# Row-max pipeline of the attention phase: the vector engine's join and three-way bf16 split of the maxima, and the place of the transposed-maximum tile in the tile stream

A Trainium2 kernel in raw Bass, reviewed for correctness before it was run.

## The reference

~~~python
import numpy as np
import jax
import jax.numpy as jnp
def _softmax(x, axis=-1):
    return jax.nn.softmax(x, axis=axis)
def _gelu(x):
    return jax.nn.gelu(x, approximate=True)
def _silu(x):
    return jax.nn.silu(x)
def _sigmoid(x):
    return jax.nn.sigmoid(x)
def _layernorm(x, axis=-1, eps=1e-05):
    m = jnp.mean(x, axis=axis, keepdims=True)
    v = jnp.var(x, axis=axis, keepdims=True)
    return (x - m) / jnp.sqrt(v + eps)
def _scatter_add(tgt, idx, src, axis=0):
    return tgt.at[idx].add(src)
def _segment_sum(src, seg, n):
    return jax.ops.segment_sum(src, seg, n)
kernel_name = 'mk_seq_postln_d1_jaxref_r8_3449e5'
def setup_inputs(seed: int=0):
    np.random.seed(seed)
    _w = jnp.asarray
    def _L0_attn_setup():
        import jax, jax.numpy as jnp
        import numpy as np
        import math
        N_EMBD = 256
        N_HEAD = 16
        RATIO_KV = 4
        N_HEAD_KV = N_HEAD // RATIO_KV
        HEAD_DIM = N_EMBD // N_HEAD
        def alibi_slopes(n_heads):
            def pow2_slopes(n):
                start = 2 ** (-2 ** (-(math.log2(n) - 3)))
                return [start * start ** i for i in range(n)]
            if math.log2(n_heads).is_integer():
                return jnp.array(pow2_slopes(n_heads), dtype=jnp.float32)
            cp2 = 2 ** math.floor(math.log2(n_heads))
            base = pow2_slopes(cp2)
            if n_heads <= 2 * cp2:
                s = base + base[0::2]
            else:
                s = base + base[0::2] + base[1::2]
            return jnp.array(s[:n_heads], dtype=jnp.float32)
        key = jax.random.key(seed)
        ks = jax.random.split(key, 5)
        B, T = (4, 256)
        scale = 1.0 / math.sqrt(N_EMBD)
        x = jax.random.normal(ks[0], (B, T, N_EMBD), dtype=jnp.float32)
        Wq = jax.random.normal(ks[1], (N_EMBD, N_EMBD), dtype=jnp.float32) * scale
        Wk = jax.random.normal(ks[2], (N_EMBD, N_HEAD_KV * HEAD_DIM), dtype=jnp.float32) * scale
        Wv = jax.random.normal(ks[3], (N_EMBD, N_HEAD_KV * HEAD_DIM), dtype=jnp.float32) * scale
        Wo = jax.random.normal(ks[4], (N_EMBD, N_EMBD), dtype=jnp.float32) * scale
        return {'x': x, 'Wq': Wq, 'Wk': Wk, 'Wv': Wv, 'Wo': Wo}
    _L0_attn_in = _L0_attn_setup()
    def _L0_ffn_setup():
        import jax, jax.numpy as jnp
        import numpy as np
        E, H, I = (8, 256, 512)
        TOP_K = 1
        B, S = (1, 256)
        key = jax.random.key(seed)
        ks = jax.random.split(key, 7)
        std = 0.02
        return {'hidden_states': jax.random.normal(ks[0], (B, S, H), dtype=jnp.float32), 'router_w': jax.random.normal(ks[1], (E, H), dtype=jnp.float32) * std, 'gate_up_proj': jax.random.normal(ks[2], (E, H, 2 * I), dtype=jnp.float32) * std, 'down_proj': jax.random.normal(ks[3], (E, I, H), dtype=jnp.float32) * std, 'shared_gate_w': jax.random.normal(ks[4], (H, I), dtype=jnp.float32) * std, 'shared_up_w': jax.random.normal(ks[5], (H, I), dtype=jnp.float32) * std, 'shared_down_w': jax.random.normal(ks[6], (I, H), dtype=jnp.float32) * std}
    _L0_ffn_in = _L0_ffn_setup()
    _d = {'L0_attn_x': _L0_attn_in['x'], 'L0_attn_Wq': _L0_attn_in['Wq'], 'L0_attn_Wk': _L0_attn_in['Wk'], 'L0_attn_Wv': _L0_attn_in['Wv'], 'L0_attn_Wo': _L0_attn_in['Wo'], 'L0_ffn_router_w': _L0_ffn_in['router_w'], 'L0_ffn_gate_up_proj': _L0_ffn_in['gate_up_proj'], 'L0_ffn_down_proj': _L0_ffn_in['down_proj'], 'L0_ffn_shared_gate_w': _L0_ffn_in['shared_gate_w'], 'L0_ffn_shared_up_w': _L0_ffn_in['shared_up_w'], 'L0_ffn_shared_down_w': _L0_ffn_in['shared_down_w']}
    _x0 = _d['L0_attn_x']
    _d['L0_attn_x'] = jax.random.normal(jax.random.fold_in(jax.random.key(seed), 1), (2, 1024, 256), dtype=_x0.dtype)
    del _x0
    return _d
def reference(L0_attn_x, L0_attn_Wq, L0_attn_Wk, L0_attn_Wv, L0_attn_Wo, L0_ffn_router_w, L0_ffn_gate_up_proj, L0_ffn_down_proj, L0_ffn_shared_gate_w, L0_ffn_shared_up_w, L0_ffn_shared_down_w):
    def _L0_attn_ref(x, Wq, Wk, Wv, Wo):
        import jax, jax.numpy as jnp
        import numpy as np
        import math
        N_EMBD = 256
        N_HEAD = 16
        RATIO_KV = 4
        N_HEAD_KV = N_HEAD // RATIO_KV
        HEAD_DIM = N_EMBD // N_HEAD
        def alibi_slopes(n_heads):
            def pow2_slopes(n):
                start = 2 ** (-2 ** (-(math.log2(n) - 3)))
                return [start * start ** i for i in range(n)]
            if math.log2(n_heads).is_integer():
                return jnp.array(pow2_slopes(n_heads), dtype=jnp.float32)
            cp2 = 2 ** math.floor(math.log2(n_heads))
            base = pow2_slopes(cp2)
            if n_heads <= 2 * cp2:
                s = base + base[0::2]
            else:
                s = base + base[0::2] + base[1::2]
            return jnp.array(s[:n_heads], dtype=jnp.float32)
        B, T, C = x.shape
        rep = N_HEAD // N_HEAD_KV
        q = (x @ Wq).reshape(B, T, N_HEAD, HEAD_DIM).transpose(0, 2, 1, 3)
        k = (x @ Wk).reshape(B, T, N_HEAD_KV, HEAD_DIM).transpose(0, 2, 1, 3)
        v = (x @ Wv).reshape(B, T, N_HEAD_KV, HEAD_DIM).transpose(0, 2, 1, 3)
        k = jnp.repeat(k, rep, axis=1)
        v = jnp.repeat(v, rep, axis=1)
        scale = 1.0 / math.sqrt(HEAD_DIM)
        att = jnp.einsum('bhqd,bhkd->bhqk', q, k) * scale
        slopes = alibi_slopes(N_HEAD)
        pos = jnp.arange(T)
        rel = pos[None, :] - pos[:, None]
        alibi = slopes[:, None, None] * rel[None, :, :].astype(jnp.float32)
        alibi = jnp.repeat(alibi, rep, axis=0)[:N_HEAD]
        att = att + alibi[None]
        causal = jnp.triu(jnp.full((T, T), -jnp.inf, dtype=jnp.float32), k=1)
        att = att + causal[None, None]
        att = jax.nn.softmax(att.astype(jnp.float32), axis=-1).astype(q.dtype)
        y = jnp.einsum('bhqk,bhkd->bhqd', att, v)
        y = y.transpose(0, 2, 1, 3).reshape(B, T, C)
        return y @ Wo
    def _L0_ffn_ref(hidden_states, router_w, gate_up_proj, down_proj, shared_gate_w, shared_up_w, shared_down_w):
        import jax, jax.numpy as jnp
        import numpy as np
        E, H, I = (8, 256, 512)
        TOP_K = 1
        B, S = (1, 256)
        orig_shape = hidden_states.shape
        x = hidden_states.reshape(-1, H)
        T = x.shape[0]
        logits = x @ router_w.T
        top_vals, top_idx = jax.lax.top_k(logits, TOP_K)
        scores = jnp.full_like(logits, -jnp.inf)
        scores = scores.at[jnp.arange(T)[:, None], top_idx].set(top_vals)
        scores = jax.nn.sigmoid(scores.astype(jnp.float32)).astype(logits.dtype)
        xr = x[None, :, :] * scores.T[:, :, None]
        gate_up = jnp.einsum('eth,ehf->etf', xr, gate_up_proj)
        gate, up = jnp.split(gate_up, 2, axis=-1)
        routed = jnp.einsum('etf,efh->eth', up * jax.nn.silu(gate), down_proj)
        routed_sum = routed.sum(axis=0)
        shared = jax.nn.silu(x @ shared_gate_w) * (x @ shared_up_w) @ shared_down_w
        return (shared + routed_sum).reshape(orig_shape)
    x = L0_attn_x
    x = _layernorm(x + _L0_attn_ref(x, L0_attn_Wq, L0_attn_Wk, L0_attn_Wv, L0_attn_Wo), axis=-1)
    x = _layernorm(x + _L0_ffn_ref(x, L0_ffn_router_w, L0_ffn_gate_up_proj, L0_ffn_down_proj, L0_ffn_shared_gate_w, L0_ffn_shared_up_w, L0_ffn_shared_down_w), axis=-1)
    return x
_drawn_inputs = setup_inputs
def setup_inputs(seed=0):
    import zlib
    import numpy as np
    out = dict(_drawn_inputs(seed))
    spreads = {}
    factors = {'L0_ffn_router_w': 6.582,
     'L0_ffn_gate_up_proj': 6.186,
     'L0_ffn_down_proj': 6.175,
     'L0_ffn_shared_gate_w': 8.0,
     'L0_ffn_shared_up_w': 8.0,
     'L0_ffn_shared_down_w': 8.0}
    for name, (base, spread) in spreads.items():
        noise = np.random.default_rng([zlib.crc32(name.encode()), seed]).standard_normal(out[name].shape)
        drawn = base * np.exp(spread * noise) if base else spread * noise
        out[name] = jnp.asarray(drawn.astype(out[name].dtype))
    for name, factor in factors.items():
        out[name] = (out[name] * factor).astype(out[name].dtype)
    return out
~~~

## The kernel before

This version passed the check below.

Parts that the change does not touch are left out, as marked.

~~~python
import concourse.bass as bass
from concourse import mybir
from contextlib import ExitStack
F32 = mybir.dt.float32
BF16 = mybir.dt.bfloat16
I32 = mybir.dt.int32
ALU = mybir.AluOpType
ACT = mybir.ActivationFunctionType
AX = mybir.AxisListType
P = 128
B, T, C = 2, 1024, 256
NTOK = B * T
NH, NG, D = 16, 4, 16
HG = NH // NG
NU = B * NG
E, H, I = 8, 256, 512
KC = C // P
NT = NTOK // P
CH = 512
NCH = NTOK // CH
TPC = CH // P
FC = I // P
NQ = T // P
M_ROWS, AL_ROWS = 3, 4
ROW0 = M_ROWS + AL_ROWS
Q_PART = (0, 0, 0, 1, 1, 2)
K_PART = (0, 1, 2, 0, 1, 0)
K_RUNS = ((0, 3), (3, 2), (5, 1))
TH0 = ROW0 + D * len(Q_PART)
SUBS = 32
TH = NQ * (P // SUBS - 1)
KROWS = TH0 + TH
assert KROWS <= P
SCALE = float(D) ** -0.5
EPS = 1e-5
MT = NTOK // P + E - 1
NZ = 4
VW = D + 1
VP = 32
STEP = 3
LOOPS = (NU - 2) // STEP
assert LOOPS * STEP == NU - 2
CF_ID, CF_SEL, CF_IOTA, CF_LE, CF_THR = 0, 128, 256, 264, 328
CF_J = CF_THR + NT
CF_TOK = CF_J + MT
CF_N = CF_TOK + NT
CB_ID, CB_TRI, CB_ONE = 0, 128, 256
CB_N = 384
def row_max_tiles():
    beside = []
    for qi in range(1, NQ):
        w = min(qi, 4) * P
        per = 4 * P // w if w != 3 * P else 1
        beside += [(qi, h, per, 0, w, LEFT) for h in range(0, HG, per)]
        if qi > 4:
            w = (qi - 4) * P
            per = 4 * P // w if w != 3 * P else 1
            beside += [(qi, h, per, 4 * P, w, RIGHT) for h in range(0, HG, per)]
    tiles, n = [], len(beside) - 1
    for qi in range(NQ):
        tiles.append((qi, 0, HG, qi * P, P, DIAG))
        tiles += beside[n * qi // NQ:n * (qi + 1) // NQ]
    return tiles + beside[n:]
def prob_group(s):
    tiles = []
    for j in range(4):
        if s <= j:
            tiles.append((j, 0, j, s, s == 0, s == j))
        else:
            qi, i, at = NQ - 1 - j, s - j - 1, NQ - 2 - 2 * j
            kb = i if i < at else qi if i == at else i - 1
            tiles.append((j, 1, qi, kb, i == 0, s == GROUPS - 1))
    return sorted(tiles, key=lambda tile: tile[2] != tile[3])
def first_tiles(n):
    lots, i = len(JOBS) - FIRST_A, n - FIRST_A
    return range(i * (NA - 1) // lots, (i + 1) * (NA - 1) // lots)
LEFT, RIGHT, DIAG = range(3)
JOBS = [(c, k) for c in (0, 1) for k in (0, 2)] + [(0, 1), (1, 1)] + [(c, k) for c in (2, 3) for k in (0, 2)] + [
    (2, 1), (3, 1)]
NJ = len(JOBS)
UNIT0_JOBS = 4
FIRST_A = 8
LEAD, AHEAD = 4, 18
BEHIND, ND = 4, 2
A_TILES = row_max_tiles()
NA = len(A_TILES) + 1
BESIDE = NA - 1 - NQ
LEAD_BESIDE = sum(tile[5] != DIAG for tile in A_TILES[:LEAD])
GROUPS = 9
SB = 3
LONG, SHORT = "SMSMSMWMSM", "SMSMSMWMS"
ORDER = (SHORT, LONG) * 4 + ("SMSMSMWS",)
assert GROUPS % STEP == 0 and sum(o.count("M") for o in ORDER) == NA
def max_index(u, t, last=False):
    if t == NA - 1:
        return u * NA + NA - 1 if last else (u + 1) * NA + LEAD - 1
    if isinstance(u, int) and u == 0:
        return t
    return u * NA + (t - 1 if t < LEAD else t)
def max_stream(u):
    own = [(u, t) for t in range(NA - 1)]
    if u == 0:
        return own
    return own[:LEAD] + [(u - 1, NA - 1)] + own[LEAD:] + ([(u, NA - 1)] if u == NU - 1 else [])
def is_diag(t):
    return t < NA - 1 and A_TILES[t][5] == DIAG
def reduce_order(u):
    own, late = max_stream(u), []
    out = []
    for at, (v, t) in enumerate(own):
        if is_diag(t):
            late.append((at + BEHIND, (v, t)))
        else:
            out.append((v, t))
        while late and late[0][0] <= at:
            out.append(late.pop(0)[1])
    assert not late
    return out
FREED_BY_ACT = [is_diag(t) for u in range(NU) for _, t in max_stream(u)]
def freed(i):
    n = sum(FREED_BY_ACT[:i + 1])
    return i + 1 - n, n
def layer(nc, x_d, xT_d, wq_d, wk_d, wv_d, wo_d, rt_d, gu_d, dn_d, sg_d, su_d, sd_d, cf_d, cb_d, al_d, one_d, zero_d, thq_d, thk_d,
          out_d):
    with ExitStack() as ctx:
        def sb(name, shape, dt=F32):
            return ctx.enter_context(nc.sbuf_tensor(name, shape, dt))
        def sem(name):
            return ctx.enter_context(nc.semaphore(name))
        qparts_d = nc.dram_tensor("qparts", [3, NU * HG * D, T], BF16, kind="Internal").ap()
        kparts_d = nc.dram_tensor("kparts", [3, NU * D, T], BF16, kind="Internal").ap()
        yT_d = nc.dram_tensor("yT", [2, 4, VP, B * NH, P], F32, kind="Internal").ap()
        rden_d = nc.dram_tensor("rden", [B, 2, 4, NH, P], F32, kind="Internal").ap()
        xs_d = nc.dram_tensor("xs", [MT * P, C + 1], F32, kind="Internal").ap()
        acc_d = nc.dram_tensor("acc", [NTOK + NZ, C], F32, kind="Internal").ap()
        ps = ctx.enter_context(nc.psum_tensor("ps", [P, 8, 512], F32))
        wgu = sb("wgu", [P, E * KC * 2 * I])
        qk_or_dn = sb("qk_or_dn", [P, E * FC * H])
        qk16 = qk_or_dn[:, :].bitcast(BF16)
        Q6 = [qk16[:, i * HG * T:(i + 1) * HG * T].rearrange("p (h t) -> p h t", h=HG) for i in range(STEP)]
        k_at = STEP * HG * T
        K6 = [qk16[:, k_at + i * T:k_at + (i + 1) * T] for i in range(STEP)]
        wdn = qk_or_dn
        wsg = sb("wsg", [P, KC, I])
        wsu = sb("wsu", [P, KC, I])
        wsd = sb("wsd", [P, FC, H])
        x_all = sb("x_all", [P, NT, C])
        probs = sb("probs", [P, 3 * 4, 512])
        pr2 = probs[:, :, :].rearrange("p a b -> p (a b)")
        xTc = pr2[:, 0:NCH * KC * CH].rearrange("p (c k t) -> p c k t", c=NCH, k=KC)
        x1T = pr2[:, 0:KC * NTOK].rearrange("p (k t) -> p k t", k=KC)
        rows = sb("rows", [P, NT, C + 1])
        V_all = sb("V_all", [P, NU, NQ, VW])
        Vs = sb("Vs", [P, STEP, NQ, VP])
        yU = sb("yU", [P, 2, 512])
        wq = yU[:, 0, :].rearrange("p (k n) -> p k n", k=KC)
        wkv = yU[:, 1, 0:KC * P].rearrange("p (k n) -> p k n", k=KC)
        wo = sb("wo", [P, KC, C])
        rt = sb("rt", [P, KC, E])
        cf = sb("cf", [P, CF_N])
        cb = sb("cb", [P, CB_N], BF16)
        tmp = sb("tmp", [P, 4096 + 2 * (C + 1)])
        t16 = tmp[:, 0:3 * 3 * CH // 2].bitcast(BF16)
        parts0 = [t16[:, r * 3 * CH:(r + 1) * 3 * CH].rearrange("p (a t) -> p a t", a=3) for r in range(3)]
        vT = tmp[NG * D:P, 3840:3840 + CH]
# ... lines 166 to 180 left out
        dg = [sb(f"dg{i}", [P, HG * P])[:, :] for i in range(ND)]
        mrest = sb("mrest", [P, HG * NQ])
        mparts = sb("mparts", [P, 3, HG * NQ], BF16)
        mrow = sb("mrow", [3 * HG * NQ, P], BF16)
        credit = sb("credit", [1, 8])
# ... lines 186 to 191 left out
        eq = sb("eq", [P, NT, E])
        mxd, mxs = eq[:, 0:HG, :], eq[:, HG:2 * HG, :]
        first = sb("first", [P, NT])
        oh = sb("oh", [P, NT, E])
# ... lines 196 to 214 left out
        def hidden_part(c, f):
            return hT0 if f == 0 and c % 2 else hT[:, f, :]
        id16 = cb[:, CB_ID:CB_ID + P]
        tri = cb[:, CB_TRI:CB_TRI + P]
# ... lines 219 to 227 left out
        s_vinit, s_vs = sem("s_vinit"), sem("s_vs")
        s_aps, s_amax, s_split, s_mparts, s_mrow = (
            sem(n) for n in ("s_aps", "s_amax", "s_split", "s_mparts", "s_mrow"))
        s_dcopy, s_dcut, s_dmax = (sem(n) for n in ("s_dcopy", "s_dcut", "s_dmax"))
        s_st, s_exp, s_mask, s_pv, s_yev = (sem(n) for n in ("s_st", "s_exp", "s_mask", "s_pv", "s_yev"))
# ... lines 233 to 250 left out
        S_QK = 16 * (2 + len(Q_PART) + len(K_RUNS))
        def a_bank(u, t):
            if u == 0 and t < NA - 1:
                return t % 3
            return (0, 1, 7)[max_index(u, t, u == NU - 1) % 3]
        def turn_count(u, last=False):
            return NU * BESIDE + NU if last else (u + 1) * BESIDE + u + 1 + LEAD_BESIDE
        block = ctx.enter_context(nc.Block())
        @block.sync
        def _(sp):
# ... lines 261 to 270 left out
            def load_unit_q(u, i):
                for s, part in enumerate(Q_PART):
                    r = ROW0 + s * D
                    sp.dma_start(Q6[i][r:r + D, :, :], qparts_d[part, bass.ds(u * HG * D, HG * D), :]
                                 .rearrange("(h d) t -> d h t", h=HG)).then_inc(s_qk[i], 16)
            def load_unit_k(u, i):
# ... lines 277 to 309 left out
            def step(u, k, last=False, more=True):
# ... lines 311 to 314 left out
                if not last:
                    max_rows(u + 1, (k + 1) % STEP, isinstance(u, int) and u == NU - 2)
                store_y(u, 1)
            def load_x(c):
# ... lines 319 to 334 left out
            for n in range(NJ):
# ... lines 336 to 338 left out
                if k < 2:
                    r, m, dst = b * NH * D + k * P, P, qparts_d
                else:
                    r, m, dst = b * NG * D, NG * D, kparts_d
                sp.dma_start(dst[:, r:r + m, col:col + CH].rearrange("a r t -> r a t"),
# ... lines 344 to 403 left out
        def _(pe):
            pe.wait_ge(s_wq, 16)
            def job(n):
# ... lines 407 to 412 left out
                for kc in range(KC):
                    w = wq[:, kc, k * P:(k + 1) * P] if k < 2 else wkv[:, kc, :]
                    mm = pe.matmul(ps[:, 4 + n % 4, :], w, xTc[:, c, kc, :], start=kc == 0, stop=kc == KC - 1)
                mm.then_inc(s_prj, 1)
# ... lines 417 to 424 left out
            def max_tile(u, k, t):
                bank = a_bank(u, t)
                i = max_index(u, t, u == NU - 1)
                if i >= 3:
                    beside, diag = freed(i - 3)
                    if FREED_BY_ACT[i - 3]:
                        pe.wait_ge(s_dcopy, diag)
                    else:
                        pe.wait_ge(s_amax, beside)
                if t == NA - 1:
                    pe.wait_ge(s_mparts, u + 1)
                    pe.transpose(ps[0:3 * HG * NQ, bank, 0:P // 2].bitcast(BF16),
                                 mparts[:, :, :].rearrange("p a b -> p (a b)"), id16).then_inc(s_aps, 1)
                    return
                qi, h0, nh, k0, w, _ = A_TILES[t]
# ... lines 440 to 443 left out
            def score(u, s, p):
                k, i = u % STEP, u * (4 * GROUPS) + 4 * s + p
                _, _, qi, kb, _, _ = prob_group(s)[p]
                if s == 0 and p == 0:
                    pe.wait_ge(s_mrow, u * 48 + 48)
                    pe.wait_ge(s_vs, u + 1)
# ... lines 450 to 469 left out
            def step(u):
                todo = max_stream(u + 1)[AHEAD:] if u + 1 < NU else []
                if u + 2 < NU:
                    todo += max_stream(u + 2)[:AHEAD]
                for s in range(1, GROUPS + 1):
                    at = 0
                    for c in ORDER[s - 1]:
                        if c == "M":
                            some(todo, 1)
                        elif c == "W":
                            weigh(u, s - 1)
                        elif s < GROUPS or u + 1 < NU:
                            score(u + s // GROUPS, s % GROUPS, at)
                            at += 1
                assert not todo
            for n in range(NJ):
                if n == 1:
                    pe.wait_ge(s_w0, 16 * 4)
                job(n)
                if n and JOBS[n - 1][1] == 2:
                    values(JOBS[n - 1][0])
                if n == FIRST_A + 1:
# ... lines 492 to 496 left out
            for t in first_tiles(NJ - 1):
                max_tile(0, 0, t)
            some(max_stream(1)[:AHEAD], AHEAD)
            for p in range(4):
                score(0, 0, p)
# ... lines 502 to 508 left out
            def project(c):
                pe.wait_ge(s_yn, c + 1)
                for t in range(TPC):
                    n = c * TPC + t
                    at = TPC - 1 - t if c % 2 else t
                    if n >= 2:
                        pe.wait_ge(s_res, n - 1)
# ... lines 516 to 590 left out
            for c in range(NCH):
                if c + 1 < NCH:
                    gate_up(FC * (c + 1))
                    gate_up(FC * (c + 1) + 1)
                else:
                    pe.wait_ge(s_slot, 1)
                    rows_T(0)
# ... lines 598 to 644 left out
        def _(act):
# ... lines 646 to 654 left out
            def copy_diag(u, t, bank):
                n = NQ * u + A_TILES[t][0]
                act.wait_ge(s_aps, max_index(u, t) + 1)
                if A_TILES[t][0] >= ND or not (isinstance(u, int) and u == 0):
                    act.wait_ge(s_dmax, n - (ND - 1))
                act.activation(dg[A_TILES[t][0] % ND], ps[:, bank, :], ACT.Copy).then_inc(s_dcopy, 1)
            later_loads = [(x_all[:], x_d, s_x), (wo[:], wo_d, s_wo), (rt[:], rt_d, s_wo), (wsg[:], sg_d, s_wsh),
                           (wsu[:], su_d, s_wsh), (wsd[:], sd_d, s_wsh)]
            for n in range(NJ):
                c, k = JOBS[n]
                m = P if k < 2 else NG * D
                act.wait_ge(s_prj, n + 1)
                if n >= 3:
                    act.wait_ge(s_pw[n % 3], 16 * (n // 3))
                act.activation(parts0[n % 3][0:m, 0, :], ps[0:m, 4 + n % 4, :], ACT.Copy).then_inc(s_ph, 1)
                i = 2 * (n - FIRST_A - 1)
                for dst, src, done in later_loads[i:i + 2] if i >= 0 else []:
                    act.dma_start(dst, src.rearrange("(k p) n -> p k n", p=P)).then_inc(done, 16)
                if k == 2:
                    if c >= 1:
                        act.wait_ge(s_vps, c)
                    act.activation(vT, ps[NG * D:P, 4 + n % 4, :], ACT.Copy).then_inc(s_vT, 1)
                if n and JOBS[n - 1][1] == 2:
                    put_values(JOBS[n - 1][0])
                if n > FIRST_A:
# ... lines 680 to 682 left out
            for t in first_tiles(NJ - 1):
                if is_diag(t):
                    copy_diag(0, t, a_bank(0, t))
            for v, t in max_stream(1)[:AHEAD]:
                if is_diag(t):
                    copy_diag(v, t, a_bank(v, t))
# ... lines 689 to 694 left out
            def step(u, like):
                todo = max_stream(like + 1)[AHEAD:] if like + 1 < NU else []
                if like + 2 < NU:
                    todo += max_stream(like + 2)[:AHEAD]
                for s in range(1, GROUPS + 1):
                    at = 0
                    for c in ORDER[s - 1]:
                        if c == "M" and todo:
                            v, t = todo.pop(0)
                            if is_diag(t):
                                copy_diag(u + v - like, t, a_bank(v, t))
                        elif c == "S" and (s < GROUPS or like + 1 < NU):
                            weight(u + s // GROUPS, s % GROUPS, at)
                            at += 1
# ... lines 709 to 712 left out
                act.wait_ge(s_pv, u * GROUPS + GROUPS + 3)
                act.wait_ge(s_yst[1], u * 16 + 16)
                act.activation(yU[:, 1, :], ps[:, 3, :], ACT.Copy).then_inc(s_yev, 1)
            for p in range(4):
                weight(0, 0, p)
            with act.Fori(0, LOOPS, 1) as it:
                for k in range(STEP):
                    step(it * STEP + k, k)
            for u in range(LOOPS * STEP, NU):
                step(u, u)
            for c in range(NCH):
                for kc in range(KC):
                    act.wait_ge(s_tp, KC * c + kc + 1)
                    act.activation(x1T[:, kc, c * CH:(c + 1) * CH], ps[:, 4 + kc, :], ACT.Copy).then_inc(s_x1T, 1)
            act.wait_ge(s_rt, 2)
            act.activation(score[:], top[:], ACT.Exp, scale=-1.0).then_inc(s_ez, 1)
            for n in range(NCH * FC):
                act.wait_ge(s_g, n + 1)
                if n >= 2:
                    act.wait_ge(s_h, n - 1)
                act.activation(sG[n % 2], ps[:, 2 * (n % 2), :], ACT.Silu).then_inc(s_sg, 1)
            def rows_T(j):
                k = j % 2
                act.wait_ge(s_et, j + 1)
                if j >= 2:
                    act.wait_ge(s_eu, j - 1)
                act.activation(xsT[k].rearrange("p k t -> p (k t)"), ps[:, 6, 0:C], ACT.Copy).then_inc(s_ete, 1)
                act.activation(tok[:, j:j + 1], xs[k][:, C:C + 1], ACT.Copy).then_inc(s_tok, 1)
            def silu(j):
                k = j % 2
                act.wait_ge(s_eg, j + 1)
                if j >= 2:
                    act.wait_ge(s_eh, j - 1)
                act.activation(esG[k], ps[:, 2 * k, :], ACT.Silu).then_inc(s_es, 1)
            def hidden_T(j):
                k = j % 2
                act.wait_ge(s_eht, j + 1)
                if j >= 2:
                    act.wait_ge(s_ed, j - 1)
                act.activation(ehT[k].rearrange("p f t -> p (f t)"), ps[:, 4 + k, :], ACT.Copy).then_inc(s_ehe, 1)
            rows_T(0)
            rows_T(1)
            silu(0)
            for j in range(MT):
                hidden_T(j)
                if j + 2 < MT:
                    rows_T(j + 2)
                if j + 1 < MT:
                    silu(j + 1)
        @block.vector
        def _(dve):
            def reduce_tile(u, t):
                qi, h0, nh, k0, w, kind = A_TILES[t]
                if kind == DIAG:
                    dve.wait_ge(s_dcut, NQ * u + qi + 1)
                    dve.tensor_reduce(mxd[:, :, qi], dg[qi % ND].rearrange("p (h w) -> p h w", h=HG), AX.X, ALU.max
                                      ).then_inc(s_dmax, 1)
                    return
                dve.wait_ge(s_aps, max_index(u, t) + 1)
                o = mx1[:, h0:h0 + nh, qi - 5] if kind == RIGHT else mx0[:, h0:h0 + nh, qi]
                dve.tensor_reduce(o, ps[:, a_bank(u, t), 0:nh * w].rearrange("p (h w) -> p h w", h=nh), AX.X,
                                  ALU.max).then_inc(s_amax, 1)
            for n in range(NJ):
                m = P if JOBS[n][1] < 2 else NG * D
                h, md, rest = parts0[n % 3][0:m, 0, :], parts0[n % 3][0:m, 1, :], rest0[n % 3][0:m, :]
                dve.wait_ge(s_ph, n + 1)
                if n >= 3:
                    dve.wait_ge(s_pl, n - 2)
                dve.tensor_tensor(rest, ps[0:m, 4 + n % 4, :], h, ALU.subtract).then_inc(s_pr, 1)
                dve.wait_ge(s_pr, n + 1)
                dve.tensor_copy(md, rest).then_inc(s_pm, 1)
                if n >= FIRST_A:
                    for i in first_tiles(n):
                        reduce_tile(*reduce_order(0)[i])
            dve.wait_ge(s_vev, NCH)
            dve.memset(credit[:, 0:1], 0.0).then_inc(s_exp, SB)
            dve.memset(credit[:, 1:2], 0.0).then_inc(s_pv, 3)
            dve.memset(credit[:, 2:3], 0.0).then_inc(s_yev, 2)
            dve.memset(credit[:, 3:4], 0.0).then_inc(s_yst[0], 16)
            dve.memset(credit[:, 4:5], 0.0).then_inc(s_yst[1], 16)
            def split_max(u):
                dve.wait_ge(s_amax, freed(max_index(u, NA - 2))[0])
                dve.tensor_tensor(mx0[:, :, 5:NQ], mx0[:, :, 5:NQ], mx1[:], ALU.max).then_inc(s_split, 1)
                dve.wait_ge(s_split, u * 5 + 1)
                dve.wait_ge(s_dmax, (u + 1) * NQ)
                dve.tensor_tensor(mxs, mx0[:], mxd, ALU.max).then_inc(s_split, 1)
                dve.wait_ge(s_split, u * 5 + 2)
                m = mxs.rearrange("p h q -> p (h q)")
                dve.tensor_scalar(mparts[:, 0, :], m, -1.0, None, ALU.mult).then_inc(s_split, 1)
                dve.wait_ge(s_split, u * 5 + 3)
                dve.scalar_tensor_tensor(mrest[:], m, -1.0, mparts[:, 0, :], ALU.mult, ALU.subtract
                                         ).then_inc(s_split, 1)
                dve.wait_ge(s_split, u * 5 + 4)
                dve.tensor_copy(mparts[:, 1, :], mrest[:]).then_inc(s_split, 1)
                dve.wait_ge(s_split, u * 5 + 5)
                dve.tensor_tensor(mparts[:, 2, :], mrest[:], mparts[:, 1, :], ALU.subtract).then_inc(s_mparts, 1)
            def turned_max(u):
                dve.wait_ge(s_aps, max_index(u, NA - 1, u == NU - 1) + 1)
                if u > 0:
                    dve.wait_ge(s_mrow, u * 48)
                dve.tensor_copy(mrow[:], ps[0:3 * HG * NQ, a_bank(u, NA - 1), 0:P // 2].bitcast(BF16)
                                ).then_inc(s_amax, 1)
            dve.wait_ge(s_vinit, 3)
            split_max(0)
            for u in range(1, NU):
                for i, (v, t) in enumerate(reduce_order(u)):
                    if t == NA - 1:
                        turned_max(v)
                    else:
                        reduce_tile(v, t)
                    if i == NA - 1:
                        split_max(u)
            def invert(b):
                dve.wait_ge(s_den, 16 * (b + 1))
                dve.reciprocal(den[:, b * P:(b + 1) * P], den[:, b * P:(b + 1) * P]).then_inc(s_rd, 1)
            invert(0)
            def normalise(c):
                dve.wait_ge(s_rb, c + 1)
                dve.tensor_tensor(yTc[c % 3], yTc[c % 3], ps[:, c % 2:c % 2 + 1, :].broadcast_to([P, KC, CH]), ALU.mult
                                  ).then_inc(s_yn, 1)
            def residual(c):
                for n in range(c * TPC, (c + 1) * TPC):
                    dve.wait_ge(s_op, n + 1)
                    dve.tensor_tensor(x_all[:, n, :], ps[:, 2 + n % 2, 0:C], x_all[:, n, :], ALU.add).then_inc(s_res, 1)
                    dve.wait_ge(s_res, n + 1)
                    dve.bn_stats(bst[:, n, :], x_all[:, n, :]).then_inc(s_bn, 1)
                for i, n in enumerate(range(c * TPC, (c + 1) * TPC)):
                    dve.wait_ge(s_bn, 2 * TPC * c + i + 1)
                    dve.bn_aggr(mv[:, n, :], bst[:, n, :]).then_inc(s_bn, 1)
            def scale_rows(c):
                for n in range(c * TPC, (c + 1) * TPC):
                    ins = dve.tensor_scalar(x_all[:, n, :], x_all[:, n, :], mv[:, n, 0:1], rstd[:, n:n + 1],
                                            ALU.subtract, ALU.mult)
                return ins
            dve.wait_ge(s_x, 16)
            normalise(0)
            for c in range(NCH):
                if c % 2 == 0:
                    normalise(c + 1)
                residual(c)
                if c == 0:
                    invert(1)
                if c == 1:
                    normalise(2)
                dve.wait_ge(s_rstd, c + 1)
                scale_rows(c).then_inc(s_x1, 1)
            count = [0]
            def chain(ins):
                count[0] += 1
                ins.then_inc(s_rt, 1)
                dve.wait_ge(s_rt, count[0])
            def over_e(ap):
                return ap.rearrange("p (n o) -> p n o", o=1).broadcast_to([P, NT, E])
            iota = cf[:, CF_IOTA:CF_IOTA + E].rearrange("p (o e) -> p o e", o=1).broadcast_to([P, NT, E])
            dve.wait_ge(s_lg, NCH)
            chain(dve.tensor_copy(lg[:, :, :].rearrange("p n e -> p (n e)"), ps[:, 6, 0:NT * E]))
            chain(dve.tensor_reduce(top[:], lg[:], AX.X, ALU.max))
            chain(dve.tensor_tensor(eq[:], lg[:], over_e(top[:]), ALU.is_equal))
            chain(dve.tensor_tensor(eq[:], eq[:], iota, ALU.mult))
            chain(dve.tensor_reduce(first[:], eq[:], AX.X, ALU.min))
            chain(dve.tensor_tensor(oh[:], iota, over_e(first[:]), ALU.is_equal))
            dve.tensor_copy(oh16[:], oh[:]).then_inc(s_oh, 1)
            dve.wait_ge(s_ez, 1)
            chain(dve.tensor_scalar(score[:], score[:], 1.0, None, ALU.add))
            dve.reciprocal(score[:], score[:]).then_inc(s_score, 1)
            def hidden(n):
                c, f = n // FC, n % FC
                dve.wait_ge(s_sg, n + 1)
                dve.wait_ge(s_u, n + 1)
                if f == 0 and c >= 2:
                    dve.wait_ge(s_dn, TPC * (c - 1))
                elif f >= 1 and c >= 1:
                    dve.wait_ge(s_dn, TPC * c)
                dve.tensor_tensor(hidden_part(c, f), sG[n % 2], ps[:, 2 * (n % 2) + 1, :], ALU.mult).then_inc(s_h, 1)
            for n in range(2):
                hidden(n)
            dve.wait_ge(s_rank, 1)
            chain(dve.tensor_copy(cnt[:], ps[:, 6, 256:256 + E]))
            chain(dve.tensor_tensor(many[:], cnt[:, :].rearrange("p (e o) -> p e o", o=1).broadcast_to([P, E, NT]),
                                    cf[:, CF_THR:CF_THR + NT].rearrange("p (o n) -> p o n", o=1)
                                    .broadcast_to([P, E, NT]), ALU.is_gt))
            chain(dve.tensor_reduce(cnt[:], many[:], AX.X, ALU.add))
            chain(dve.tensor_tensor(cum[:], cnt[:, :].rearrange("p (o e) -> p o e", o=1).broadcast_to([P, E, E]),
                                    cf[:, CF_LE:CF_LE + E * E].rearrange("p (a b) -> p a b", a=E), ALU.mult))
            chain(dve.tensor_reduce(end[:], cum[:], AX.X, ALU.add))
            chain(dve.tensor_tensor(start[:], end[:], cnt[:], ALU.subtract))
            chain(dve.tensor_scalar(start[:], start[:], float(P), None, ALU.mult))
            chain(dve.tensor_tensor(place[:], ps[:, 7, 0:NT * E].rearrange("p (n e) -> p n e", e=E),
                                    start[:, :].rearrange("p (o e) -> p o e", o=1).broadcast_to([P, NT, E]), ALU.add))
            chain(dve.tensor_tensor(place[:], place[:], oh[:], ALU.mult))
            chain(dve.tensor_reduce(slotf[:], place[:], AX.X, ALU.add))
            chain(dve.tensor_copy(slot[:], slotf[:]))
# ... lines 905 to 907 left out
            chain(dve.tensor_reduce(etf[:], after[:], AX.X, ALU.add))
            chain(dve.tensor_scalar(etf[:], etf[:], float(E - 1), None, ALU.min))
            dve.tensor_copy(et[:], etf[:]).then_inc(s_slot, 1)
            for n in range(2, FC):
# ... lines 912 to 922 left out
            def hidden_rows(j):
# ... lines 924 to 926 left out
                if j >= 2:
                    dve.wait_ge(s_eht, j - 1)
                dve.tensor_tensor(eh[k], esG[k], ps[:, 2 * k + 1, :], ALU.mult).then_inc(s_eh, 1)
            def add_rows(j):
                k = j % NZ
# ... lines 932 to 938 left out
            def finish(j):
                k = j % NZ
                dve.wait_ge(s_zmv, j + 1)
                dve.wait_ge(s_zrs, 2 * j + 2)
                dve.tensor_scalar(z[k], z[k], zmv[k][:, 0:1], zrs[k][:], ALU.subtract, ALU.mult).then_inc(s_fin, 1)
            hidden_rows(0)
            for j in range(MT):
# ... lines 946 to 952 left out
        def _(pool):
# ... lines 954 to 967 left out
            for n in range(NJ):
                m = P if JOBS[n][1] < 2 else NG * D
                pool.wait_ge(s_pm, n + 1)
                pool.tensor_tensor(parts0[n % 3][0:m, 2, :], rest0[n % 3][0:m, :], parts0[n % 3][0:m, 1, :],
                                   ALU.subtract).then_inc(s_pl, 1)
                if n >= FIRST_A:
                    for t in first_tiles(n):
# ... lines 975 to 992 left out
            def mask_probs(u, s):
                pool.wait_ge(s_exp, u * (4 * GROUPS) + 4 * s + 1 + SB)
                tile = probs[:, 4 * (s % 3), :].rearrange("p (h t) -> p h t", h=HG)
                pool.affine_select(tile, tile, [[0, HG], [1, P]], ALU.is_ge, zero, base=0, channel_multiplier=-1
                                   ).then_inc(s_mask, 1)
            for v, t in max_stream(1)[:AHEAD]:
                if is_diag(t):
                    cut_diag(v, t)
            mask_probs(0, 0)
            for u in range(NU):
                todo = max_stream(u + 1)[AHEAD:] if u + 1 < NU else []
                if u + 2 < NU:
                    todo += max_stream(u + 2)[:AHEAD]
                for s in range(1, GROUPS + 1):
                    at = 0
                    for c in ORDER[s - 1]:
                        if c == "M" and todo:
                            v, t = todo.pop(0)
                            if is_diag(t):
                                cut_diag(v, t)
                        elif c == "S" and (s < GROUPS or u + 1 < NU):
                            if at == 0 and s != GROUPS - 1:
                                mask_probs(u + s // GROUPS, s % GROUPS)
                            at += 1
                    if s == 2 and u + 2 < NU:
                        pool.wait_ge(s_pv, u * GROUPS + 3)
                        values(u + 2, (u + 2) % STEP)
                    if s == 4 and u == 1:
                        zero_slots()
                    if s in (4, 6) and 2 <= u < NU - 2:
                        load_gate_up(2 * u - 4 + s // 6)
            def inverse_root(c, done, value, out_sem, n_out):
                v = slice(c * TPC, (c + 1) * TPC)
                pool.wait_ge(done, value)
                pool.tensor_scalar(rstd[:, v], mv[:, v, 1], EPS, None, ALU.add).then_inc(s_half, 1)
                pool.wait_ge(s_half, n_out)
                pool.tensor_tensor(rstd[:, v], rstd[:, v], half[:, v], ALU.pow).then_inc(out_sem, 1)
# ... lines 1030 to 1035 left out
            for n in range(NT):
                pool.tensor_scalar(rows[:, n, 0:C], x_all[:, n, :], score[:, n:n + 1], None, ALU.mult
                                   ).then_inc(s_xsc, 1)
            for n in range(NT):
                pool.wait_ge(s_xsc, n + 2)
                pool.indirect_dma_start(xs_d, bass.IndirectOffsetOnAxis(ap=slot[:, n:n + 1], axis=0), rows[:, n, :],
                                        None).then_inc(s_sc, 16)
            pool.wait_ge(s_sc, 16 * NT)
            pool.wait_ge(s_accd, 16 * NCH)
            def fetch(j):
                pool.wait_ge(s_tok, j + 1)
                if j >= NZ:
                    pool.wait_ge(s_out[j % NZ], (j // NZ) * 16)
                pool.indirect_dma_start(z[j % NZ], None, acc_d, bass.IndirectOffsetOnAxis(ap=tok[:, j:j + 1], axis=0)
                                        ).then_inc(s_zin[j % NZ], 16)
            def spread_of(j):
                k = j % NZ
                pool.wait_ge(s_zmv, j + 1)
                pool.tensor_scalar(zrs[k][:], zmv[k][:, 1:2], EPS, None, ALU.add).then_inc(s_zrs, 1)
                pool.wait_ge(s_zrs, 2 * j + 1)
                pool.tensor_tensor(zrs[k][:], zrs[k][:], half[:, 0:1], ALU.pow).then_inc(s_zrs, 1)
            def store(j):
                pool.wait_ge(s_fin, j + 1)
                pool.indirect_dma_start(out_d, bass.IndirectOffsetOnAxis(ap=tok[:, j:j + 1], axis=0), z[j % NZ], None
                                        ).then_inc(s_out[j % NZ], 16)
            for j in range(2):
# ... lines 1062 to 1069 left out
def constants():
# ... lines 1071 to 1073 left out
    cf[:, CF_ID:CF_ID + P] = np.eye(P)
    cf[0:NH, CF_SEL:CF_SEL + P] = np.arange(P)[None, :] % NH == np.arange(NH)[:, None]
    cf[:, CF_IOTA:CF_IOTA + E] = np.arange(E) - E
    cf[:, CF_THR:CF_THR + NT] = np.arange(NT) * P
    cf[:, CF_LE:CF_LE + E * E] = (np.arange(E)[None, :] <= np.arange(E)[:, None]).ravel()
    cf[:, CF_J:CF_J + MT] = np.arange(MT)
    cf[:, CF_TOK:CF_TOK + NT] = np.arange(NT)[None, :] * P + np.arange(P)[:, None]
    a = np.arange(P)
    cb = np.zeros((P, CB_N), np.float32)
    cb[:, CB_ID:CB_ID + P] = np.eye(P)
    cb[:, CB_TRI:CB_TRI + P] = a[:, None] < a[None, :]
    cb[:, CB_ONE:CB_ONE + P] = 1
    cb = cb.astype(bf16)
    base = 2.0 ** (-2.0 ** -1)
    slopes = np.array([base * base ** i for i in range(NG)], np.float32).astype(np.float64)
    rest = np.arange(T)[None, :] * slopes[:, None] / SCALE
    al = np.zeros((NG, AL_ROWS, T), bf16)
    for p in range(AL_ROWS):
# ... lines 1092 to 1095 left out
    zero = np.zeros((M_ROWS, HG * T), bf16)
    at = np.array([t for t in range(T) if t % P and t % SUBS == 0])
    thk = (np.arange(T)[None, :] >= at[:, None]).astype(bf16)
    thq = np.tile(np.where(np.arange(T)[None, :] < at[:, None], -1e37, 0), (1, HG)).astype(bf16)
    return {"cf": cf, "cb": cb, "al": al, "one": one, "zero": zero, "thq": thq, "thk": thk}
def kernel(L0_attn_x, L0_attn_Wq, L0_attn_Wk, L0_attn_Wv, L0_attn_Wo, L0_ffn_router_w, L0_ffn_gate_up_proj,
# ... lines 1102 to 1115 left out
    aps = [nc.dram_tensor(f"in_{n}", a.shape, mybir.dt.from_np(a.dtype), kind="ExternalInput").ap()
           for n, a in arrays.items()]
    out = nc.dram_tensor("out", (NTOK + NZ, C), F32, kind="ExternalOutput").ap()
# ... lines 1119 to 1122 left out
~~~

## The change

The change takes the serial chain that turns a unit's row maxima into three bf16 parts off the vector engine's critical path. `join_max` still runs after a unit's last reduction, but the four dependent split steps are now spread one by one behind the first four reductions of the next unit, so their semaphore latency is covered by useful work. The transposed-maximum tile moves from stream position 4 to position 6 (`LEAD`) so that the split is finished when the tensor engine reaches it. `AHEAD` grows from 18 to 19 so that the tile still comes in time for the next unit's scores.

~~~diff
--- before.py
+++ after.py
@@ -79,10 +79,12 @@
     (2, 1), (3, 1)]
 NJ = len(JOBS)
 UNIT0_JOBS = 4
 FIRST_A = 8
-LEAD, AHEAD = 4, 18
+LEAD, AHEAD = 6, 19
 BEHIND, ND = 4, 2
+SPLITS = 4
+assert SPLITS < LEAD
 A_TILES = row_max_tiles()
 NA = len(A_TILES) + 1
 BESIDE = NA - 1 - NQ
 LEAD_BESIDE = sum(tile[5] != DIAG for tile in A_TILES[:LEAD])
@@ -789,40 +791,48 @@
             dve.memset(credit[:, 1:2], 0.0).then_inc(s_pv, 3)
             dve.memset(credit[:, 2:3], 0.0).then_inc(s_yev, 2)
             dve.memset(credit[:, 3:4], 0.0).then_inc(s_yst[0], 16)
             dve.memset(credit[:, 4:5], 0.0).then_inc(s_yst[1], 16)
-            def split_max(u):
+            m = mxs.rearrange("p h q -> p (h q)")
+            def join_max(u):
                 dve.wait_ge(s_amax, freed(max_index(u, NA - 2))[0])
                 dve.tensor_tensor(mx0[:, :, 5:NQ], mx0[:, :, 5:NQ], mx1[:], ALU.max).then_inc(s_split, 1)
                 dve.wait_ge(s_split, u * 5 + 1)
                 dve.wait_ge(s_dmax, (u + 1) * NQ)
                 dve.tensor_tensor(mxs, mx0[:], mxd, ALU.max).then_inc(s_split, 1)
-                dve.wait_ge(s_split, u * 5 + 2)
-                m = mxs.rearrange("p h q -> p (h q)")
-                dve.tensor_scalar(mparts[:, 0, :], m, -1.0, None, ALU.mult).then_inc(s_split, 1)
-                dve.wait_ge(s_split, u * 5 + 3)
-                dve.scalar_tensor_tensor(mrest[:], m, -1.0, mparts[:, 0, :], ALU.mult, ALU.subtract
-                                         ).then_inc(s_split, 1)
-                dve.wait_ge(s_split, u * 5 + 4)
-                dve.tensor_copy(mparts[:, 1, :], mrest[:]).then_inc(s_split, 1)
-                dve.wait_ge(s_split, u * 5 + 5)
-                dve.tensor_tensor(mparts[:, 2, :], mrest[:], mparts[:, 1, :], ALU.subtract).then_inc(s_mparts, 1)
+            def split_max(u, part):
+                dve.wait_ge(s_split, u * 5 + 2 + part)
+                if part == 0:
+                    dve.tensor_scalar(mparts[:, 0, :], m, -1.0, None, ALU.mult).then_inc(s_split, 1)
+                elif part == 1:
+                    dve.scalar_tensor_tensor(mrest[:], m, -1.0, mparts[:, 0, :], ALU.mult, ALU.subtract
+                                             ).then_inc(s_split, 1)
+                elif part == 2:
+                    dve.tensor_copy(mparts[:, 1, :], mrest[:]).then_inc(s_split, 1)
+                else:
+                    dve.tensor_tensor(mparts[:, 2, :], mrest[:], mparts[:, 1, :], ALU.subtract).then_inc(s_mparts, 1)
             def turned_max(u):
                 dve.wait_ge(s_aps, max_index(u, NA - 1, u == NU - 1) + 1)
                 if u > 0:
                     dve.wait_ge(s_mrow, u * 48)
                 dve.tensor_copy(mrow[:], ps[0:3 * HG * NQ, a_bank(u, NA - 1), 0:P // 2].bitcast(BF16)
                                 ).then_inc(s_amax, 1)
             dve.wait_ge(s_vinit, 3)
-            split_max(0)
+            join_max(0)
             for u in range(1, NU):
                 for i, (v, t) in enumerate(reduce_order(u)):
                     if t == NA - 1:
+                        if v == NU - 1:
+                            join_max(v)
+                            for part in range(SPLITS):
+                                split_max(v, part)
                         turned_max(v)
                     else:
                         reduce_tile(v, t)
-                    if i == NA - 1:
-                        split_max(u)
+                    if i < SPLITS:
+                        split_max(u - 1, i)
+                    if i == NA - 1 and u < NU - 1:
+                        join_max(u)
             def invert(b):
                 dve.wait_ge(s_den, 16 * (b + 1))
                 dve.reciprocal(den[:, b * P:(b + 1) * P], den[:, b * P:(b + 1) * P]).then_inc(s_rd, 1)
             invert(0)
~~~

## The check

The check is the build for the chip, then a run in the instruction-level simulator with its race detector on. The run must end, and the outputs must be finite and agree with the reference within bounds. The ways it can end:

A. it passes
B. a data race: two accesses to the same memory (SBUF, PSUM or DRAM) that nothing orders, a PSUM bank conflict among them
C. a semaphore race: a wait that different increments can meet, or an increment or clear that is not ordered with a wait and can change what the wait sees
D. deadlock or hang: instructions wait on each other for ever, whether the build finds the cycle, the simulator stops, or the run times out
E. NaN or inf turns up in an output or on the way
F. wrong values: finite, but they differ from the reference by more than the check allows
G. a read of memory that was never written or still holds another tile's data, or an access out of bounds
H. the build refuses the kernel: no space, an operand or instruction that the hardware rules do not allow, or a check of the builder such as low-precision accumulation
I. the chip stops the program with an error

## The review, before the run

**Stream arithmetic.** `row_max_tiles` gives 30 beside tiles and 8 diagonal ones, so `NA` is 39. The M's in `ORDER` sum to 4·9+3 = 39. A middle unit's stream now runs D0, b0, b1, b2, D1, b3, turn, b4, and so on. For unit 1, `max_index` gives D0 to b3 indices 38 to 43, the turn 39+5 = 44 and t=6 index 45, so there is no gap or repeat. A `todo` holds 20+19 = 39 items, or 21 in step 6, so `assert not todo` holds.

**s_amax.** `LEAD_BESIDE` becomes 4, because tiles 0..5 include D0 and D1. `reduce_order` yields b0, b1, b2, D0, b3, turn. The turned copy of unit u is therefore increment 30(u+1)+u+4+1, which is `turn_count(u)`. Non-diagonal reductions stay in stream order, so `freed` still names the right count for the tensor engine.

**s_split and s_mparts.** Join adds two and parts 0 to 2 add one each, five per unit. Part p waits for `u * 5 + 2 + part`, so every read-after-write in the chain is covered. Loop u runs the parts of u-1 for u = 1..7. The last unit runs join and all parts just before its own turn, and `u < NU - 1` prevents a second join. At that join `s_amax` stands at 240+7 = 247, equal to `freed(310)[0]`.

**Buffers.**
- `mparts`: part 0 of the next unit comes after `turned_max`, which waited on `s_aps` for the transpose. Safe.
- `mxs` and `mxd` are disjoint halves of the rows of `eq` in use. D0 of the next unit overwrites `mxd` at i=3, after part 0 has waited for join. Safe.
- `mrow`: `dve.wait_ge(s_mrow, u * 48)` is kept. Safe.
- `dg`: D0 is reduced before D2 is copied, through `s_dmax`. Safe.

**PSUM.** The turn's index is now 2 mod 3, so it uses bank 7 instead of bank 0. Writer and reader both go through `a_bank`, and 39 is a multiple of 3, so the static bank in the ACT loop stays right. The owner three tiles back is b2, waited through `s_amax`.

**Deadlock.** The turn now needs D0 of the following unit to be reduced, because part 3 follows it at i=3. D0 is M20 and the turn is M26 of a step. ACT copies D0 and Pool cuts it at M20, and neither needs anything the tensor engine issues after M26. `score(u+1, 0, 0)` comes after M35. In the prologue the tensor engine could already not finish its ahead tiles without that D0 reduction, since D2's copy waits for it. D0 also moves ahead of the W in group 5. Its loads should depend on unit u-1 having released its slot, not on that W; the SP lines are partly left out.

**Least trusted place.** Join's second instruction, `dve.tensor_tensor(mxs, mx0[:], mxd, ALU.max)`, reads all of `mx0`. The next vector instruction is the next unit's b0 reduction, which writes `mx0[:, 0:4, 1]` after waiting only on `s_aps`. The old code put four `s_split` waits between them. This is a write after a read on one in-order engine. The Trainium skill's VectorE page describes the next operation as not starting until the pipe has emptied, and its stale-data warning concerns reads after writes. The reduction therefore cannot overtake the read. `scale_rows` already relies on in-order completion by signalling only its last instruction. A detector that also demands a semaphore for this case would report a race on `mx0`.

**Other points.** The closure's `m` is rebound to the `mxs` view after the job loop and before any split. Shapes, dtypes and values are those of the old chain. ACT's runtime units are never unit 0, so `max_index`'s special case is not missed.

Chances: A 80%, B 11%, C 1%, D 5%, E 0.5%, F 1.5%, G 0.5%, H 0.5%, I 0%.

Forecast: A

## The result

The version failed with a data race.

~~~text
RaceCondition: Single-core race (core 0)
WRITE(mx0) without proper synchronization with prior op READ(mx0) which is DVE instruction #69, but this WRITE is only synchronized with DVE instructions through #68.
Prior Instruction I-6137 : DVE TensorTensor wait:S[s_dmax]>=8 out=[dt.float32@eq_set+32:[[128, 128], [1, 32]]] in=[dt.float32@mx0_set:[[32, 128], [1, 32]], dt.float32@eq_set:[[128, 128], [1, 32]]] op=AluOpType.max  update:S[s_split]++1
Current Instruction I-6139 : DVE TensorReduce wait:S[s_aps]>=40 out=[dt.float32@mx0_set+1:[[32, 128], [8, 4]]] in=[dt.float32@ps_set:[[4096, 128], [128, 4], [1, 128]]] op=AluOpType.max axis=AxisListType.X  update:S[s_amax]++1
~~~

## The repair

A later version passed the same check. Against the failing version:

~~~diff
--- before.py
+++ after.py
@@ -814,28 +814,28 @@
                 dve.wait_ge(s_aps, max_index(u, NA - 1, u == NU - 1) + 1)
                 if u > 0:
                     dve.wait_ge(s_mrow, u * 48)
                 dve.tensor_copy(mrow[:], ps[0:3 * HG * NQ, a_bank(u, NA - 1), 0:P // 2].bitcast(BF16)
                                 ).then_inc(s_amax, 1)
             dve.wait_ge(s_vinit, 3)
             join_max(0)
             for u in range(1, NU):
                 for i, (v, t) in enumerate(reduce_order(u)):
+                    if i < SPLITS:
+                        split_max(u - 1, i)
                     if t == NA - 1:
                         if v == NU - 1:
                             join_max(v)
                             for part in range(SPLITS):
                                 split_max(v, part)
                         turned_max(v)
                     else:
                         reduce_tile(v, t)
-                    if i < SPLITS:
-                        split_max(u - 1, i)
                     if i == NA - 1 and u < NU - 1:
                         join_max(u)
             def invert(b):
                 dve.wait_ge(s_den, 16 * (b + 1))
                 dve.reciprocal(den[:, b * P:(b + 1) * P], den[:, b * P:(b + 1) * P]).then_inc(s_rd, 1)
             invert(0)
             def normalise(c):
                 dve.wait_ge(s_rb, c + 1)
                 dve.tensor_tensor(yTc[c % 3], yTc[c % 3], ps[:, c % 2:c % 2 + 1, :].broadcast_to([P, KC, CH]), ALU.mult
~~~

## Which parts matter

Each of these was run through the same check:

- only the part of the repair at lines 823 to 823 (from `if t == NA - 1:`) of the failing version: failed with a data race ("RaceCondition: Single-core race (core 0) / WRITE(mparts) without proper synchronization with prior op WRITE(mparts) which is DVE instruction #70, but this WRITE is only synchronized with DVE instructions through #69. / Prior Instruction I-6139 : DVE TensorScalarPtr wait:S[s_split]>=2 out=[dt.bfloat16@mparts_set:[[96, 128], [1, 32]]] in=[dt.float32@eq_set+32:[[128, 128], [1, 32]], -1] op0=AluOpType.mult reverse0=False op1=AluOpType.bypass reverse1=False apply_transpose=False is_tensor_scalar_addr=False is_scalar_tensor_tensor=False is_tensor_tensor_scan=F")
- only the part of the repair at lines 831 to 832 (from `if i < SPLITS:`) of the failing version: failed with a data race, as before

## Why

`join_max` ends with `dve.tensor_tensor(mxs, mx0[:], mxd, ALU.max).then_inc(s_split, 1)`. This reads all of `mx0` and raises `s_split` to `u * 5 + 2`. The only wait for that value is `dve.wait_ge(s_split, u * 5 + 2 + part)` with `part` 0, at the top of `split_max`. In the old `split_max` it followed the read at once. In the failing version it comes after the next unit's first reduction, because the loop calls `reduce_tile(v, t)` first and only then `if i < SPLITS: split_max(u - 1, i)`.

The message can be counted out for the first case.

1. `join_max(0)` runs before the loop. Its second instruction waits for `s_dmax` at `(0 + 1) * NQ` = 8, and the prior instruction in the message shows `S[s_dmax]>=8`.
2. Loop trip `u` = 1 starts with `reduce_order(1)`. Stream position 0 is the diagonal tile t = 0, which is held back `BEHIND` = 4 places. Item 0 is therefore t = 1.
3. `max_index(1, 1)` is 39 + 0 = 39, so the reduction waits for `s_aps` at 40. The current instruction shows `S[s_aps]>=40`.
4. That tile has `qi` = 1 and four heads, so it writes `mx0[:, 0:4, 1]`. The message prints this as `mx0_set+1:[[32, 128], [8, 4]]`.

At the write, the wait by the vector engine that reaches furthest into its own work is the one for `s_split` at 1, inside `join_max`; the later wait on `s_dmax` concerns reductions before the join. The `s_split` wait covers the first join instruction, #68. The read is #69. The wait on `s_aps` concerns the tensor engine's scores and says nothing about #69. Hence "only synchronized with DVE instructions through #68".

By the code, the same pair recurs at each hand-over: the joins of units 0 to 6 are each followed by the next unit's item 0. The last unit is free of it, since its join is followed directly by its four parts. The tool stopped at the first case.

The repair moves the two lines `if i < SPLITS:` and `split_max(u - 1, i)` ahead of the branch that calls `reduce_tile`. Part 0's wait for `u * 5 + 2` now stands between the read of `mx0` and the first write to it. This is a real ordering on the completion of the read, so it cures the missing order rather than hiding it. The other parts each come one reduction earlier but still lie between reductions, so most of the spreading remains.

The partial runs show that the move is one edit in two halves.

- With only the insertion, the `mx0` report is gone. The new report is on `mparts`, with part 0 (`op0=AluOpType.mult`, `wait:S[s_split]>=2`) as the prior write. By the code each part of units 0 to 6 is then called twice. The second part 0 waits again only for 2, a value `s_split` has already reached before the first part 0 completes. The current instruction of that report is not printed, so naming it the second part 0 is a reading of the code.
- With only the removal, the reduction still follows the join directly, and the run fails as before. The parts of units 0 to 6 would then be missing altogether; what that would do after the race was not reached.

The changes to `LEAD`, `AHEAD` and the position of the turned tile are kept in the passing version and have no part in the fault.

The smaller alternative, a bare wait on `s_split` at the end of `join_max`, would order the same pair; not run.

## On a chip

Nothing shown settles it. The Trainium skill's VectorE page (VectorE: DVE Perf Modes) reports stale data on a same-engine read after a write and says the drain is not a data-visibility fence, but it measures no write after a read between two instructions. From the code, the join reads 32 elements per partition while the reduction must take in 128 PSUM columns before its first result, so harm looks unlikely, but no run on a chip was shown.

## The review in hindsight

The review found the exact pair. It named the read by `dve.tensor_tensor(mxs, mx0[:], mxd, ALU.max)`, the b0 reduction that writes `mx0[:, 0:4, 1]`, and the removed `s_split` waits. It also said a strict detector "would report a race on `mx0`", yet it gave B 11% and forecast A.

The step that went wrong is "The reduction therefore cannot overtake the read." That argues about the chip, while the check was a race detector, and the detector's rule for a write after a read on one engine was assumed. The drain passage was also read too generously: the same page says the gap is no data-visibility fence and that an operation which is not held starts earlier.

The precedent offered, `scale_rows`, does not bear on the case. Its instructions write disjoint rows and signal once at the end; none overwrites what an unwaited one reads. The old `split_max` was the better guide: its wait for `u * 5 + 2` stood between this read and the next unit's writes to `mx0`.

The counts for `s_amax`, `s_split` and the stream were consistent with the report and with the repaired version passing.

## What to carry to other kernels

When a chain of instructions is cut up and spread between other work, list what each removed or delayed wait protected besides the next link of the chain. Here the wait that fed the split also ordered a read of `mx0` before the next unit's overwrite. The race detector asked here for a semaphore on a write after a read although both are on the same in-order engine, so program order alone does not close such a suspicion. For each buffer the chain reads, check that a wait on its last read stands before the first interleaved instruction that overwrites it; for `mx0` that was the first link's wait.
